# Start-up reordering in the DLRM tower kernel: first-pair turns, Gram blocks and picks on TensorE, table splitting and id conversion on VectorE

A Trainium2 kernel in raw Bass, reviewed for correctness before it was run.

## The reference

~~~python
import numpy as np
import jax
import jax.numpy as jnp
def _softmax(x, axis=-1):
    return jax.nn.softmax(x, axis=axis)
def _gelu(x):
    return jax.nn.gelu(x, approximate=True)
def _silu(x):
    return jax.nn.silu(x)
def _sigmoid(x):
    return jax.nn.sigmoid(x)
def _layernorm(x, axis=-1, eps=1e-05):
    m = jnp.mean(x, axis=axis, keepdims=True)
    v = jnp.var(x, axis=axis, keepdims=True)
    return (x - m) / jnp.sqrt(v + eps)
def _scatter_add(tgt, idx, src, axis=0):
    return tgt.at[idx].add(src)
def _segment_sum(src, seg, n):
    return jax.ops.segment_sum(src, seg, n)
kernel_name = 'mk_dlrm_tower_d1_rec_r8_011a5e'
def setup_inputs(seed: int=0):
    np.random.seed(seed)
    _w = jnp.asarray
    def _rec_inputs():
        import jax
        import jax.numpy as jnp
        _tk = jax.random.key(seed)
        ids = jnp.stack([jax.random.randint(jax.random.fold_in(_tk, 200 + f), (2048,), 0, v, jnp.int32) for f, v in enumerate([1000, 1250, 12500, 1250, 125000, 1250, 12500, 1000, 1000, 1250, 1000, 12500, 1250, 12500, 1000, 1250, 12500, 1000, 1000, 1000, 12500, 1250, 1000, 1000, 1250, 1000])], axis=1)
        tbl_0 = 0.05 * jax.random.normal(jax.random.fold_in(_tk, 500 + 0), (1000, 128), jnp.float32)
        tbl_1 = 0.05 * jax.random.normal(jax.random.fold_in(_tk, 500 + 1), (1250, 128), jnp.float32)
        tbl_2 = 0.05 * jax.random.normal(jax.random.fold_in(_tk, 500 + 2), (12500, 128), jnp.float32)
        tbl_3 = 0.05 * jax.random.normal(jax.random.fold_in(_tk, 500 + 3), (1250, 128), jnp.float32)
        tbl_4 = 0.05 * jax.random.normal(jax.random.fold_in(_tk, 500 + 4), (125000, 128), jnp.float32)
        tbl_5 = 0.05 * jax.random.normal(jax.random.fold_in(_tk, 500 + 5), (1250, 128), jnp.float32)
        tbl_6 = 0.05 * jax.random.normal(jax.random.fold_in(_tk, 500 + 6), (12500, 128), jnp.float32)
        tbl_7 = 0.05 * jax.random.normal(jax.random.fold_in(_tk, 500 + 7), (1000, 128), jnp.float32)
        tbl_8 = 0.05 * jax.random.normal(jax.random.fold_in(_tk, 500 + 8), (1000, 128), jnp.float32)
        tbl_9 = 0.05 * jax.random.normal(jax.random.fold_in(_tk, 500 + 9), (1250, 128), jnp.float32)
        tbl_10 = 0.05 * jax.random.normal(jax.random.fold_in(_tk, 500 + 10), (1000, 128), jnp.float32)
        tbl_11 = 0.05 * jax.random.normal(jax.random.fold_in(_tk, 500 + 11), (12500, 128), jnp.float32)
        tbl_12 = 0.05 * jax.random.normal(jax.random.fold_in(_tk, 500 + 12), (1250, 128), jnp.float32)
        tbl_13 = 0.05 * jax.random.normal(jax.random.fold_in(_tk, 500 + 13), (12500, 128), jnp.float32)
        tbl_14 = 0.05 * jax.random.normal(jax.random.fold_in(_tk, 500 + 14), (1000, 128), jnp.float32)
        tbl_15 = 0.05 * jax.random.normal(jax.random.fold_in(_tk, 500 + 15), (1250, 128), jnp.float32)
        tbl_16 = 0.05 * jax.random.normal(jax.random.fold_in(_tk, 500 + 16), (12500, 128), jnp.float32)
        tbl_17 = 0.05 * jax.random.normal(jax.random.fold_in(_tk, 500 + 17), (1000, 128), jnp.float32)
        tbl_18 = 0.05 * jax.random.normal(jax.random.fold_in(_tk, 500 + 18), (1000, 128), jnp.float32)
        tbl_19 = 0.05 * jax.random.normal(jax.random.fold_in(_tk, 500 + 19), (1000, 128), jnp.float32)
        tbl_20 = 0.05 * jax.random.normal(jax.random.fold_in(_tk, 500 + 20), (12500, 128), jnp.float32)
        tbl_21 = 0.05 * jax.random.normal(jax.random.fold_in(_tk, 500 + 21), (1250, 128), jnp.float32)
        tbl_22 = 0.05 * jax.random.normal(jax.random.fold_in(_tk, 500 + 22), (1000, 128), jnp.float32)
        tbl_23 = 0.05 * jax.random.normal(jax.random.fold_in(_tk, 500 + 23), (1000, 128), jnp.float32)
        tbl_24 = 0.05 * jax.random.normal(jax.random.fold_in(_tk, 500 + 24), (1250, 128), jnp.float32)
        tbl_25 = 0.05 * jax.random.normal(jax.random.fold_in(_tk, 500 + 25), (1000, 128), jnp.float32)
        _rk = jax.random.fold_in(_tk, 7)
        r_dense_output = -0.000520686 + 1.00062 * jax.random.normal(jax.random.fold_in(_rk, 101), (2048, 128), jnp.float32)
        W_top1 = 0.0405887 * jax.random.normal(jax.random.fold_in(_tk, 801), (607, 512), jnp.float32)
        W_top2 = 0.0441942 * jax.random.normal(jax.random.fold_in(_tk, 802), (512, 256), jnp.float32)
        W_top3 = 0.0625 * jax.random.normal(jax.random.fold_in(_tk, 803), (256, 1), jnp.float32)
        b_top1 = jnp.zeros((512,), jnp.float32)
        b_top2 = jnp.zeros((256,), jnp.float32)
        return (r_dense_output, ids, tbl_0, tbl_1, tbl_2, tbl_3, tbl_4, tbl_5, tbl_6, tbl_7, tbl_8, tbl_9, tbl_10, tbl_11, tbl_12, tbl_13, tbl_14, tbl_15, tbl_16, tbl_17, tbl_18, tbl_19, tbl_20, tbl_21, tbl_22, tbl_23, tbl_24, tbl_25, W_top1, b_top1, W_top2, b_top2, W_top3)
    r_dense_output, ids, tbl_0, tbl_1, tbl_2, tbl_3, tbl_4, tbl_5, tbl_6, tbl_7, tbl_8, tbl_9, tbl_10, tbl_11, tbl_12, tbl_13, tbl_14, tbl_15, tbl_16, tbl_17, tbl_18, tbl_19, tbl_20, tbl_21, tbl_22, tbl_23, tbl_24, tbl_25, W_top1, b_top1, W_top2, b_top2, W_top3 = _rec_inputs()
    def _L0_rec_setup():
        import jax, jax.numpy as jnp
        import numpy as np
        B, NUM_SPARSE, D = (2048, 26, 128)
        key = jax.random.key(seed)
        k1, k2 = jax.random.split(key)
        dense_output = jax.random.normal(k1, (B, D), dtype=jnp.float32)
        embeddings = jax.random.normal(k2, (B, NUM_SPARSE, D), dtype=jnp.float32)
        return {'dense_output': dense_output, 'embeddings': embeddings}
    _L0_rec_all = _L0_rec_setup()
    _L0_rec_in = {k: v for k, v in _L0_rec_all.items() if k in ()}
    del _L0_rec_all
    return {'r_dense_output': r_dense_output, 'ids': ids, 'tbl_0': tbl_0, 'tbl_1': tbl_1, 'tbl_2': tbl_2, 'tbl_3': tbl_3, 'tbl_4': tbl_4, 'tbl_5': tbl_5, 'tbl_6': tbl_6, 'tbl_7': tbl_7, 'tbl_8': tbl_8, 'tbl_9': tbl_9, 'tbl_10': tbl_10, 'tbl_11': tbl_11, 'tbl_12': tbl_12, 'tbl_13': tbl_13, 'tbl_14': tbl_14, 'tbl_15': tbl_15, 'tbl_16': tbl_16, 'tbl_17': tbl_17, 'tbl_18': tbl_18, 'tbl_19': tbl_19, 'tbl_20': tbl_20, 'tbl_21': tbl_21, 'tbl_22': tbl_22, 'tbl_23': tbl_23, 'tbl_24': tbl_24, 'tbl_25': tbl_25, 'W_top1': W_top1, 'b_top1': b_top1, 'W_top2': W_top2, 'b_top2': b_top2, 'W_top3': W_top3}
def reference(r_dense_output, ids, tbl_0, tbl_1, tbl_2, tbl_3, tbl_4, tbl_5, tbl_6, tbl_7, tbl_8, tbl_9, tbl_10, tbl_11, tbl_12, tbl_13, tbl_14, tbl_15, tbl_16, tbl_17, tbl_18, tbl_19, tbl_20, tbl_21, tbl_22, tbl_23, tbl_24, tbl_25, W_top1, b_top1, W_top2, b_top2, W_top3):
    import jax
    import jax.numpy as jnp
    def _L0_rec_ref(dense_output, embeddings):
        import jax, jax.numpy as jnp
        import numpy as np
        B, NUM_SPARSE, D = (2048, 26, 128)
        combined = jnp.concatenate([dense_output[:, None, :], embeddings], axis=1)
        interactions = jnp.einsum('bfd,bgd->bfg', combined, combined)
        F = combined.shape[1]
        iu, ju = jnp.triu_indices(F, k=1)
        interactions_flat = interactions[:, iu, ju]
        return jnp.concatenate([dense_output, interactions_flat], axis=1)
    e = jnp.stack([tbl_0[ids[:, 0]], tbl_1[ids[:, 1]], tbl_2[ids[:, 2]], tbl_3[ids[:, 3]], tbl_4[ids[:, 4]], tbl_5[ids[:, 5]], tbl_6[ids[:, 6]], tbl_7[ids[:, 7]], tbl_8[ids[:, 8]], tbl_9[ids[:, 9]], tbl_10[ids[:, 10]], tbl_11[ids[:, 11]], tbl_12[ids[:, 12]], tbl_13[ids[:, 13]], tbl_14[ids[:, 14]], tbl_15[ids[:, 15]], tbl_16[ids[:, 16]], tbl_17[ids[:, 17]], tbl_18[ids[:, 18]], tbl_19[ids[:, 19]], tbl_20[ids[:, 20]], tbl_21[ids[:, 21]], tbl_22[ids[:, 22]], tbl_23[ids[:, 23]], tbl_24[ids[:, 24]], tbl_25[ids[:, 25]]], axis=1)
    z = _L0_rec_ref(r_dense_output, e)
    z = z.reshape(z.shape[0], -1)
    h = jnp.concatenate([z, r_dense_output], axis=1)
    h = jnp.maximum(h @ W_top1 + b_top1, 0.0)
    h = jnp.maximum(h @ W_top2 + b_top2, 0.0)
    y = h @ W_top3
    return y
_drawn_inputs = setup_inputs
def setup_inputs(seed=0):
    import zlib
    import numpy as np
    out = dict(_drawn_inputs(seed))
    spreads = {'b_top1': (0.0, 0.1), 'b_top2': (0.0, 0.1)}
    factors = {}
    for name, (base, spread) in spreads.items():
        noise = np.random.default_rng([zlib.crc32(name.encode()), seed]).standard_normal(out[name].shape)
        drawn = base * np.exp(spread * noise) if base else spread * noise
        out[name] = jnp.asarray(drawn.astype(out[name].dtype))
    for name, factor in factors.items():
        out[name] = (out[name] * factor).astype(out[name].dtype)
    return out
~~~

## The kernel before

This version passed the check below.

~~~python
from contextlib import ExitStack
import concourse.bass as bass
from concourse import mybir
F32 = mybir.dt.float32
F32R = mybir.dt.float32r
U32 = mybir.dt.uint32
F16 = mybir.dt.float16
I32 = mybir.dt.int32
ALU = mybir.AluOpType
ACT = mybir.ActivationFunctionType
P = 128
D = 128
TABLE_ROWS = [1000, 1250, 12500, 1250, 125000, 1250, 12500, 1000, 1000, 1250, 1000, 12500, 1250,
              12500, 1000, 1250, 12500, 1000, 1000, 1000, 12500, 1250, 1000, 1000, 1250, 1000]
SELECTED = [0, 7, 8, 10, 14, 17, 18]
FETCHED = [f for f in range(len(TABLE_ROWS)) if f not in SELECTED]
SLOTS = [0] + [1 + f for f in SELECTED] + [1 + f for f in FETCHED]
LATE = SELECTED[5:]
F = len(SLOTS)
K_MAX = (F - 1) // 2
PAIRS = F * (F - 1) // 2
ZC = 3
ZK = PAIRS // ZC
SUB = 32
QUADS = P // SUB
GM = P - SUB + F
ROWS = 1000
CHUNKS = 8
CR = ROWS // CHUNKS
PARTS = 2
LEADING = 0xFFFFF000
STAGES = 4
RING = 3
NS = len(SELECTED)
NL = len(LATE)
NE = NS - NL
NF = len(FETCHED)
S0 = 1 + NS
GROUP_SIZES = [4, 4, 4, 4, 2, 1]
GROUPS = [(S0 + sum(GROUP_SIZES[:g]), S0 + sum(GROUP_SIZES[:g + 1])) for g in range(len(GROUP_SIZES))]
NG = len(GROUPS)
assert GROUPS[-1][1] == F
GRAMS = 4
GB = SUB // GRAMS
TURNS = NG + 1
SKIPPED = 2
BANKS = 2
def group_turn(i, u, g):
    if isinstance(i, int) and i == 0:
        return SKIPPED + u * NG + g
    return i * (2 * TURNS) + (u * TURNS + (g + 1 if g else 0))
def pairs_turn(i, u, last=False):
    return i * (2 * TURNS) + (2 * TURNS + u if last else (u + 2) * TURNS + 1)
def turn_bank(u, g, first):
    return group_turn(0, u, g) % BANKS if first else (u * TURNS + (g + 1 if g else 0)) % BANKS
def pairs_bank(u, last):
    return pairs_turn(0, u, last) % BANKS
def pair_rows():
    first = {}
    n = D
    for a in range(F):
        for b in range(a + 1, F):
            first[a, b] = n
            n += 1
    rows = []
    for k in range(1, K_MAX + 1):
        for f in range(F):
            a, b = SLOTS[f], SLOTS[(f + k) % F]
            rows.append(first[min(a, b), max(a, b)])
    return rows
def tower(nc, dense_t, ids_fetched, ids_selected, tables, w1_pairs, w1_dense, w2, w3, b1, b2, out):
    B = dense_t.shape[1]
    H1 = w1_dense.shape[2]
    H2 = w2.shape[1]
    C1 = H1 // P
    N = 2 * P
    NP = B // N
    ROW = CHUNKS * D
    assert (C1, GRAMS, NG, NS, NL) == (4, 4, 6, 7, 2)
    with ExitStack() as ctx:
        def sb(name, shape, dt):
            return ctx.enter_context(nc.sbuf_tensor(name, shape, dt))
        def psum(name, shape):
            return ctx.enter_context(nc.psum_tensor(name, shape, F32))
        def sem(name):
            return ctx.enter_context(nc.semaphore(name))
        ident = sb("ident", [P, P], F32)
        row_i = sb("row_i", [CR, 1], I32)
        row_id = sb("row_id", [CR, 1], F32)
        w1z = sb("w1z", [ZK, ZC, H1], F32)
        w1ab = sb("w1ab", [P, 2, H1], F32)
        w1d = sb("w1d", [P, H1], F32)
        w2s = sb("w2s", [P, C1, H2], F32)
        b1s = sb("b1s", [P, C1], F32)
        w3s = sb("w3s", [P, H2], F32)
        b2s = sb("b2s", [P, H2], F32)
        parts = sb("parts", [CR, NS, PARTS, ROW], F32R)
        idx = sb("idx", [P, 2, NF + NL], I32)
        late_rows = sb("late_rows", [P, 2, NL, D], F32)
        rows = sb("rows", [P, 2, NF, D], F32)
        ids_b = sb("ids_b", [CR, NS, N], I32)
        ids_s = sb("ids_s", [CR, NS, N], F16)
        onehot = sb("onehot", [CR, RING, CHUNKS, N], F32R)
        staged = sb("staged", [P, S0, N], F32)
        feat = sb("feat", [P, 2, P, SUB], F32)
        gram = sb("gram", [P, 2, F, SUB], F32)
        z = sb("z", [P, 2, F + K_MAX, SUB], F32)
        pairs = sb("pairs", [P, 2, K_MAX, F], F32)
        zt = sb("zt", [P, ZC + 1, N], F32)
        h1 = sb("h1", [P, C1, N], F32)
        h2 = sb("h2", [P, 2, H2], F32)
        h2w = sb("h2w", [P, 2, H2], F32)
        y = sb("y", [P, B // P], F32)
        yt = sb("yt", [B // P, P], F32)
        staging = feat[0:CR, 1, :, :].rearrange("p s f -> p (s f)")
        tables_s = [staging[:, k * ROW:(k + 1) * ROW] for k in range(STAGES)]
        leading = [z[0:CR, :, :, :].rearrange("p u g f -> p (u g f)")[:, k * ROW:(k + 1) * ROW]
                   for k in range(2)]
        turn_ps = psum("turn_ps", [P, 2, 512])
        gram_ps = psum("gram_ps", [P, 2, GB * P])
        pick_ps = psum("pick_ps", [P, 512])[:, 0:N]
        mlp_ps = psum("mlp_ps", [P, 512])[:, 0:N]
        ids_in = [sem(f"ids_in{u}") for u in range(2)]
        rows_in = [[sem(f"rows_in{u}_{g}") for g in range(NG)] for u in range(2)]
        late_in = [sem(f"late_in{u}") for u in range(2)]
        ids_b_in = sem("ids_b_in")
        staged_in = sem("staged_in")
        zt_in = sem("zt_in")
        table_in = [sem(f"table_in{o}") for o in range(NS)]
        w1z_in = sem("w1z_in")
        w1ab_in = sem("w1ab_in")
        mlp_in = sem("mlp_in")
        y_out = sem("y_out")
        pool_passed = sem("pool_passed")
        sp_passed = sem("sp_passed")
        ident_zero = sem("ident_zero")
        ident_done = sem("ident_done")
        row_i_done = sem("row_i_done")
        row_id_done = sem("row_id_done")
        feat_zero = sem("feat_zero")
        w1d_done = sem("w1d_done")
        leading_done = sem("leading_done")
        high_done = sem("high_done")
        low_done = sem("low_done")
        late_turned = sem("late_turned")
        late_taken = sem("late_taken")
        turned = sem("turned")
        turn_taken = sem("turn_taken")
        staged_taken = sem("staged_taken")
        ids_s_done = sem("ids_s_done")
        onehot_done = sem("onehot_done")
        picked = sem("picked")
        pick_taken = sem("pick_taken")
        grammed = sem("grammed")
        gram_taken = sem("gram_taken")
        z_done = sem("z_done")
        pairs_done = sem("pairs_done")
        hidden = sem("hidden")
        hidden_taken = sem("hidden_taken")
        second = sem("second")
        second_taken = sem("second_taken")
        scored = sem("scored")
        y_turned = sem("y_turned")
        yt_done = sem("yt_done")
        rows_free = TURNS * 2
        def columns(half):
            return slice(0, N) if half is None else slice(half * P, (half + 1) * P)
        block = ctx.enter_context(nc.Block())
        @block.sync
        def _(sp):
            def load_ids(i, u):
                sp.dma_start(idx[:, u, :], ids_fetched[bass.ds(i * N + u * P, P), :])\
                    .then_inc(ids_in[u], 16)
            def load_ids_b(i):
                sp.dma_start(ids_b[:, :, :], ids_selected[:, bass.ds(i * N, N)]
                             .rearrange("(a t) n -> a t n", a=1).to_broadcast([CR, NS, N]))\
                    .then_inc(ids_b_in, 16)
            def load_dense(i):
                sp.dma_start(staged[:, 0, :], dense_t[:, bass.ds(i * N, N)]).then_inc(staged_in, 16)
            def load_zt(i):
                sp.dma_start(zt[:, ZC, :], dense_t[:, bass.ds(i * N, N)]).then_inc(zt_in, 16)
            def load_table(o):
                sp.dma_start(tables_s[o % STAGES], tables[SELECTED[o]].rearrange("(r c) d -> r (c d)", c=CHUNKS))\
                    .then_inc(table_in[o], 16)
            load_ids(0, 0)
            load_table(0)
            load_ids_b(0)
            load_table(1)
            load_ids(0, 1)
            for o in range(2, STAGES):
                load_table(o)
            load_dense(0)
            load_zt(0)
            for o in range(STAGES, NS):
                sp.wait_ge(low_done, o - STAGES + 1)
                load_table(o)
            sp.wait_ge(ids_s_done, 1)
            load_ids_b(1)
            last_group = 16 * (GROUPS[-1][1] - GROUPS[-1][0])
            def next_ids(i, u):
                sp.wait_ge(rows_in[u][NG - 1], i * last_group + last_group)
                sp.sem_inc(sp_passed, 1)
                load_ids(i + 1, u)
            def next_dense(i):
                sp.wait_ge(staged_taken, i * 2 + 2)
                sp.sem_inc(sp_passed, 1)
                load_dense(i + 1)
            def next_ids_b(i):
                sp.wait_ge(ids_s_done, i + 2)
                sp.sem_inc(sp_passed, 1)
                load_ids_b(i + 2)
            def pair(i):
                next_ids(i, 0)
                next_dense(i)
                next_ids(i, 1)
                sp.wait_ge(hidden, i * C1)
                sp.sem_inc(sp_passed, 1)
                load_zt(i)
            def after_rows(i, u, g):
                sp.wait_ge(rows_in[u][g], (i + 1) * 16 * (GROUPS[g][1] - GROUPS[g][0]))
            def load_w1z(c):
                sp.dma_start(w1z[:, c, :], w1_pairs[c * ZK:(c + 1) * ZK, :]).then_inc(w1z_in, 16)
            def load_w2(half):
                c = slice(half * C1 // 2, (half + 1) * C1 // 2)
                sp.dma_start(w2s[:, c, :], w2.rearrange("(c k) n -> k c n", c=C1)[:, c, :]).then_inc(mlp_in, 16)
            next_ids(0, 0)
            next_dense(0)
            after_rows(0, 1, 0)
            load_w1z(0)
            after_rows(0, 1, 1)
            load_w1z(1)
            after_rows(0, 1, 2)
            load_w1z(2)
            next_ids(0, 1)
            sp.dma_start(w1ab[:, 0, :], w1_dense[0]).then_inc(w1ab_in, 16)
            after_rows(1, 0, 0)
            sp.dma_start(w1ab[:, 1, :], w1_dense[1]).then_inc(w1ab_in, 16)
            after_rows(1, 0, 1)
            load_w2(0)
            sp.dma_start(b1s[:, :], b1).then_inc(mlp_in, 16)
            after_rows(1, 0, 2)
            load_w2(1)
            after_rows(1, 0, 3)
            sp.dma_start(w3s[:, :], w3.to_broadcast([P, H2])).then_inc(mlp_in, 16)
            sp.dma_start(b2s[:, :], b2.to_broadcast([P, H2])).then_inc(mlp_in, 16)
            next_ids_b(0)
            with sp.Fori(1, NP - 2) as i:
                pair(i)
                next_ids_b(i)
            pair(NP - 2)
            sp.wait_ge(hidden, (NP - 1) * C1)
            load_zt(NP - 1)
            sp.wait_ge(yt_done, 1)
            sp.dma_start(out.rearrange("(t p) a -> t (p a)", p=P), yt[:, :]).then_inc(y_out, 16)
            sp.wait_ge(y_out, 16)
        @block.gpsimd
        def _(pool):
            pool.memset(ident[:, :], 0.0).then_inc(ident_zero, 1)
            pool.wait_ge(ident_zero, 1)
            pool.affine_select(out=ident[:, :], in_=ident[:, :], compare_op=ALU.not_equal, fill=1.0,
                               base=0, pattern=[[-1, P]], channel_multiplier=1).then_inc(ident_done, 1)
            pool.iota(row_i[:, :], pattern=[[0, 1]], base=0, channel_multiplier=CHUNKS)\
                .then_inc(row_i_done, 1)
            def fetch(to, u, n, table, landed):
                pool.indirect_dma_start(to, None, tables[table],
                                        bass.IndirectOffsetOnAxis(ap=idx[:, u, n:n + 1], axis=0))\
                    .then_inc(landed, 16)
            def fetch_tile(i, u, first=False, last=False):
                pool.wait_ge(ids_in[u], i * 16 + 16)
                if not first and not last:
                    pool.sem_inc(pool_passed, 1)
                if last:
                    for n in range(NL):
                        fetch(late_rows[:, u, n, :], u, NF + n, LATE[n], late_in[u])
                for g, (a, b) in enumerate(GROUPS):
                    if not first:
                        pool.wait_ge(turned, i * (2 * TURNS) + (u * TURNS + g + SKIPPED + 1))
                        if not last:
                            pool.sem_inc(pool_passed, 1)
                    for s in range(a, b):
                        fetch(rows[:, u, s - S0, :], u, s - S0, FETCHED[s - S0], rows_in[u][g])
            for u in range(2):
                fetch_tile(0, u, first=True)
            with pool.Fori(1, NP - 1) as i:
                for u in range(2):
                    fetch_tile(i, u)
            for u in range(2):
                fetch_tile(NP - 1, u, last=True)
        @block.tensor
        def _(pe):
            def turn_rows(i, u, g, first=False):
                a, b = GROUPS[g]
                bank = turn_bank(u, g, first)
                pe.wait_ge(rows_in[u][g], i * (16 * (b - a)) + 16 * (b - a))
                pe.wait_ge(turn_taken, group_turn(i, u, g) + 1)
                for s in range(a, b):
                    t = pe.transpose(turn_ps[:, bank, (s - a) * P:(s - a + 1) * P],
                                     rows[:, u, s - S0, :], ident[:, :])
                t.then_inc(turned, 1)
            def gram_blocks(i, u, c, last=False):
                if c == 0:
                    pe.wait_ge(turn_taken, group_turn(i, u, NG - 1) + (BANKS + 1))
                    pe.wait_ge(staged_taken, i * 2 + (u + 1))
                    if last:
                        pe.wait_ge(late_taken, u + 1)
                pe.wait_ge(gram_taken, i * (2 * GRAMS) + (u * GRAMS + c + 1))
                for k in range(GB):
                    j = c * GB + k
                    m = pe.matmul(gram_ps[0:GM, c % 2, k * P:k * P + QUADS * F]
                                  .rearrange("p (s g) -> p s g", s=QUADS),
                                  feat[:, u, j * QUADS:(j + 1) * QUADS, :].rearrange("d s f -> d (s f)")[:, 0:GM],
                                  feat[:, u, j * QUADS:(j + 1) * QUADS, 0:F],
                                  start=True, stop=True)
                m.then_inc(grammed, 1)
            def turn_pairs(i, u, last=False):
                pe.wait_ge(pairs_done, i * 2 + (u + 1))
                pe.wait_ge(turn_taken, pairs_turn(i, u, last) + 1)
                flat = pairs[:, u, :, :].rearrange("p k f -> p (k f)")
                for c in range(ZC):
                    t = pe.transpose(turn_ps[0:ZK, pairs_bank(u, last), c * P:(c + 1) * P],
                                     flat[:, c * ZK:(c + 1) * ZK], ident[:, :])
                t.then_inc(turned, 1)
            def pick(i, o):
                pe.wait_ge(onehot_done, i * NS + (o + 1))
                pe.wait_ge(pick_taken, i * NS + (o + 1))
                for c in range(CHUNKS):
                    for q in range(PARTS):
                        m = pe.matmul(pick_ps, parts[:, o, q, c * D:(c + 1) * D],
                                      onehot[:, o % RING, c, :], start=(c == 0 and q == 0),
                                      stop=(c == CHUNKS - 1 and q == PARTS - 1))
                m.then_inc(picked, 1)
            def layer1(i, n, ps=mlp_ps, half=None, last=False):
                x = columns(half)
                if n == 0:
                    pe.wait_ge(turn_taken, pairs_turn(i, 0 if half == 0 else 1, last) + (BANKS + 1))
                    pe.wait_ge(zt_in, i * 16 + 16)
                for c in range(ZC):
                    pe.matmul(ps[:, x], w1z[:, c, n * P:(n + 1) * P], zt[0:ZK, c, x],
                              start=(c == 0), stop=False)
                pe.matmul(ps[:, x], w1d[:, n * P:(n + 1) * P], zt[:, ZC, x],
                          start=False, stop=True).then_inc(hidden, 1)
            def layer1_in_turn(i, n):
                if n == 0:
                    pe.wait_ge(second_taken, i * 2 + 1)
                else:
                    pe.wait_ge(hidden_taken, i * C1 + n)
                layer1(i, n)
            def layer2(i, u, ps=mlp_ps):
                for c in range(C1):
                    m = pe.matmul(ps, h1[:, c, u * P:(u + 1) * P], w2s[:, c, :],
                                  start=(c == 0), stop=(c == C1 - 1))
                m.then_inc(second, 1)
            def layer2_in_turn(i, u):
                if u == 0:
                    pe.wait_ge(hidden_taken, i * C1 + C1)
                else:
                    pe.wait_ge(second_taken, i * 2 + 2)
                layer2(i, u)
            def turn_late(u):
                pe.wait_ge(late_in[u], 16 * NL)
                if u == 0:
                    pe.wait_ge(pick_taken, (NP - 1) * NS + (NE + 1))
                else:
                    pe.wait_ge(late_taken, u)
                for n in range(NL):
                    t = pe.transpose(pick_ps[:, n * P:(n + 1) * P], late_rows[:, u, n, :], ident[:, :])
                t.then_inc(late_turned, 1)
            pe.sem_inc(turned, rows_free + SKIPPED)
            pe.wait_ge(ident_done, 1)
            for o in range(NS):
                if o < NG:
                    turn_rows(0, 0, o, first=True)
                pe.wait_ge(high_done, o + 1)
                pe.wait_ge(low_done, o + 1)
                pick(0, o)
            def pair(i, before_last=False):
                gram_blocks(i, 0, 0)
                turn_rows(i, 1, 0)
                gram_blocks(i, 0, 1)
                turn_pairs(i - 1, 1)
                turn_rows(i, 1, 1)
                gram_blocks(i, 0, 2)
                layer1_in_turn(i - 1, 0)
                turn_rows(i, 1, 2)
                gram_blocks(i, 0, 3)
                layer1_in_turn(i - 1, 1)
                turn_rows(i, 1, 3)
                pick(i + 1, 0)
                layer1_in_turn(i - 1, 2)
                turn_rows(i, 1, 4)
                pick(i + 1, 1)
                turn_rows(i, 1, 5)
                layer1_in_turn(i - 1, 3)
                gram_blocks(i, 1, 0)
                pick(i + 1, 2)
                turn_rows(i + 1, 0, 0)
                gram_blocks(i, 1, 1)
                turn_pairs(i, 0)
                pick(i + 1, 3)
                turn_rows(i + 1, 0, 1)
                gram_blocks(i, 1, 2)
                pick(i + 1, 4)
                layer2_in_turn(i - 1, 0)
                turn_rows(i + 1, 0, 2)
                gram_blocks(i, 1, 3)
                if not before_last:
                    pick(i + 1, 5)
                turn_rows(i + 1, 0, 3)
                if before_last:
                    turn_late(0)
                turn_rows(i + 1, 0, 4)
                if not before_last:
                    pick(i + 1, 6)
                turn_rows(i + 1, 0, 5)
                layer2_in_turn(i - 1, 1)
            gram_blocks(0, 0, 0)
            turn_rows(0, 1, 0, first=True)
            gram_blocks(0, 0, 1)
            turn_rows(0, 1, 1, first=True)
            pick(1, 0)
            gram_blocks(0, 0, 2)
            turn_rows(0, 1, 2, first=True)
            pick(1, 1)
            gram_blocks(0, 0, 3)
            turn_rows(0, 1, 3, first=True)
            pick(1, 2)
            turn_rows(0, 1, 4, first=True)
            pick(1, 3)
            turn_rows(0, 1, 5, first=True)
            pick(1, 4)
            gram_blocks(0, 1, 0)
            turn_rows(1, 0, 0)
            gram_blocks(0, 1, 1)
            pick(1, 5)
            turn_pairs(0, 0)
            turn_rows(1, 0, 1)
            gram_blocks(0, 1, 2)
            pick(1, 6)
            turn_rows(1, 0, 2)
            gram_blocks(0, 1, 3)
            turn_rows(1, 0, 3)
            turn_rows(1, 0, 4)
            turn_rows(1, 0, 5)
            pe.wait_ge(w1z_in, 16 * ZC)
            pe.wait_ge(w1d_done, 1)
            pe.wait_ge(mlp_in, 80)
            with pe.Fori(1, NP - 2) as i:
                pair(i)
            pair(NP - 2, before_last=True)
            i = NP - 1
            gram_blocks(i, 0, 0, last=True)
            turn_rows(i, 1, 0)
            gram_blocks(i, 0, 1)
            turn_pairs(i - 1, 1)
            turn_rows(i, 1, 1)
            gram_blocks(i, 0, 2)
            turn_late(1)
            pe.wait_ge(second_taken, (i - 1) * 2 + 1)
            layer1(i - 1, 0)
            turn_rows(i, 1, 2)
            gram_blocks(i, 0, 3)
            pe.wait_ge(late_taken, 2)
            layer1(i - 1, 1, ps=pick_ps)
            turn_rows(i, 1, 3)
            pe.wait_ge(hidden_taken, (i - 1) * C1 + 1)
            layer1(i - 1, 2)
            pe.wait_ge(hidden_taken, (i - 1) * C1 + 2)
            layer1(i - 1, 3, ps=pick_ps)
            turn_rows(i, 1, 4)
            turn_rows(i, 1, 5)
            pe.wait_ge(hidden_taken, (i - 1) * C1 + C1)
            layer2(i - 1, 0)
            layer2(i - 1, 1, ps=pick_ps)
            gram_blocks(i, 1, 0, last=True)
            gram_blocks(i, 1, 1)
            turn_pairs(i, 0, last=True)
            gram_blocks(i, 1, 2)
            gram_blocks(i, 1, 3)
            pe.wait_ge(second_taken, i * 2)
            layer1(i, 0, half=0, last=True)
            pe.wait_ge(second_taken, i * 2 + 1)
            layer1(i, 1, ps=pick_ps, half=0)
            pe.wait_ge(hidden_taken, i * C1 + 1)
            layer1(i, 2, half=0)
            pe.wait_ge(hidden_taken, i * C1 + 2)
            layer1(i, 3, ps=pick_ps, half=0)
            turn_pairs(i, 1, last=True)
            pe.wait_ge(hidden_taken, i * C1 + C1)
            layer2(i, 0)
            layer1(i, 0, ps=pick_ps, half=1, last=True)
            pe.wait_ge(second_taken, i * 2 + 2)
            layer1(i, 1, half=1)
            pe.wait_ge(hidden_taken, (i + 1) * C1 + 1)
            layer1(i, 2, ps=pick_ps, half=1)
            pe.wait_ge(hidden_taken, (i + 1) * C1 + 2)
            layer1(i, 3, half=1)
            pe.wait_ge(hidden_taken, (i + 1) * C1 + C1)
            layer2(i, 1, ps=pick_ps)
            pe.wait_ge(scored, NP * 2)
            pe.transpose(mlp_ps[0:B // P, 0:P], y[:, :], ident[:, :]).then_inc(y_turned, 1)
        @block.vector
        def _(dve):
            def convert_ids(i):
                dve.wait_ge(ids_b_in, i * 16 + 16)
                dve.tensor_scalar(ids_s[:, :, :], ids_b[:, :, :], row_id[:, 0:1], None, ALU.subtract)\
                    .then_inc(ids_s_done, 1)
            def make_onehot(i, o, first=False):
                dve.wait_ge(ids_s_done, i + 1)
                if o >= RING:
                    dve.wait_ge(picked, i * NS + (o - RING + 1))
                elif not first:
                    before = max(k for k in range(NS) if k % RING == o)
                    dve.wait_ge(picked, i * NS - (NS - before - 1))
                for c in range(CHUNKS):
                    t = dve.tensor_scalar(onehot[:, o % RING, c, :], ids_s[:, o, :], float(c),
                                          None, ALU.is_equal)
                t.then_inc(onehot_done, 1)
            def cut_leading(o, table, to):
                dve.wait_ge(table_in[o], 16)
                dve.tensor_scalar(to.bitcast(U32), table.bitcast(U32), LEADING, None, ALU.bitwise_and)\
                    .then_inc(leading_done, 1)
            def make_low(o, table, cut):
                dve.wait_ge(leading_done, o + 1)
                dve.tensor_tensor(parts[:, o, 1, :], table, cut, ALU.subtract).then_inc(low_done, 1)
            def place_late(u):
                dve.wait_ge(late_turned, u + 1)
                dve.tensor_copy(feat[:, u, :, S0 - NL:S0].rearrange("d p s -> d s p"),
                                pick_ps[:, 0:NL * P].rearrange("d (s p) -> d s p", p=P)).then_inc(late_taken, 1)
            def place_staged(i, u, last=False):
                slots = S0 - NL if last else S0
                dve.wait_ge(pick_taken, i * NS + (slots - 1 + 1))
                dve.wait_ge(staged_in, i * 16 + 16)
                dve.tensor_copy(feat[:, u, :, 0:slots].rearrange("d p s -> d s p"),
                                staged[:, 0:slots, u * P:(u + 1) * P]).then_inc(staged_taken, 1)
            def place_rows(i, u, g, first=False):
                a, b = GROUPS[g]
                dve.wait_ge(turned, group_turn(i, u, g) + (rows_free + 1))
                dve.tensor_copy(feat[:, u, :, a:b].rearrange("d p s -> d s p"),
                                turn_ps[:, turn_bank(u, g, first), 0:(b - a) * P]
                                .rearrange("d (s p) -> d s p", p=P)).then_inc(turn_taken, 1)
            def make_z(i, u):
                dve.wait_ge(gram_taken, i * (2 * GRAMS) + ((u + 1) * GRAMS + 2))
                dve.transpose(z[:, u, 0:F, :], gram[:, u, :, :])
                dve.transpose(z[:, u, F:F + K_MAX, :], gram[:, u, 0:K_MAX, :]).then_inc(z_done, 1)
                dve.wait_ge(z_done, i * 2 + (u + 3))
                flat = z[:, u, :, :].rearrange("p g f -> p (g f)")
                diagonals = bass.AP(flat.tensor, flat.offset + SUB,
                                    [list(flat.ap[0]), [SUB, K_MAX], [SUB + 1, F]])
                dve.tensor_copy(pairs[:, u, :, :], diagonals).then_inc(pairs_done, 1)
            def place_pairs(i, u, last=False):
                dve.wait_ge(turned, pairs_turn(i, u, last) + (rows_free + 1))
                dve.tensor_copy(zt[0:ZK, 0:ZC, u * P:(u + 1) * P].rearrange("k c (j s) -> k c s j", s=QUADS),
                                turn_ps[0:ZK, pairs_bank(u, last), 0:ZC * P]
                                .rearrange("k (c s j) -> k c s j", c=ZC, s=QUADS))\
                    .then_inc(turn_taken, 1)
            dve.sem_inc(turn_taken, BANKS + SKIPPED)
            dve.memset(feat[:, 0, :, F:SUB], 0.0).then_inc(feat_zero, 1)
            for u in range(2):
                dve.memset(gram[:, u, :, :], 0.0).then_inc(z_done, 1)
            dve.wait_ge(row_i_done, 1)
            dve.tensor_copy(row_id[:, :], row_i[:, :]).then_inc(row_id_done, 1)
            dve.wait_ge(row_id_done, 1)
            for o in range(NS):
                if o >= 2:
                    dve.wait_ge(high_done, o - 1)
                cut_leading(o, tables_s[o % STAGES], leading[o % 2])
                if o == 0:
                    convert_ids(0)
                make_onehot(0, o, first=True)
                make_low(o, tables_s[o % STAGES], leading[o % 2])
            place_staged(0, 0)
            dve.memset(feat[:, 1, :, F:SUB], 0.0).then_inc(feat_zero, 1)
            def score(i, u, ps=mlp_ps):
                dve.wait_ge(second, i * 2 + (u + 1))
                dve.tensor_tensor(h2[:, u, :], ps, b2s[:, :], ALU.add).then_inc(second_taken, 1)
                dve.wait_ge(second_taken, i * 2 + (u + 2))
                dve.scalar_tensor_tensor(h2w[:, u, :], h2[:, u, :], 0.0, w3s[:, :], ALU.max, ALU.mult,
                                         accum_out=y[:, bass.ds(i * 2 + u, 1)]).then_inc(scored, 1)
            def pair(i, before_last=False):
                place_rows(i, 1, 0)
                place_staged(i, 1)
                place_pairs(i - 1, 1)
                place_rows(i, 1, 1)
                convert_ids(i + 1)
                make_onehot(i + 1, 0)
                place_rows(i, 1, 2)
                make_onehot(i + 1, 1)
                place_rows(i, 1, 3)
                make_onehot(i + 1, 2)
                make_z(i, 0)
                place_rows(i, 1, 4)
                place_rows(i, 1, 5)
                make_onehot(i + 1, 3)
                place_rows(i + 1, 0, 0)
                make_onehot(i + 1, 4)
                place_pairs(i, 0)
                place_rows(i + 1, 0, 1)
                if not before_last:
                    make_onehot(i + 1, 5)
                place_rows(i + 1, 0, 2)
                score(i - 1, 0)
                if not before_last:
                    make_onehot(i + 1, 6)
                place_rows(i + 1, 0, 3)
                if before_last:
                    place_late(0)
                place_rows(i + 1, 0, 4)
                place_rows(i + 1, 0, 5)
                place_staged(i + 1, 0, last=before_last)
                make_z(i, 1)
                score(i - 1, 1)
            dve.sem_inc(second_taken, 1)
            place_staged(0, 1)
            convert_ids(1)
            place_rows(0, 1, 0, first=True)
            make_onehot(1, 0)
            place_rows(0, 1, 1, first=True)
            make_onehot(1, 1)
            place_rows(0, 1, 2, first=True)
            make_onehot(1, 2)
            place_rows(0, 1, 3, first=True)
            make_onehot(1, 3)
            place_rows(0, 1, 4, first=True)
            make_onehot(1, 4)
            place_rows(0, 1, 5, first=True)
            make_onehot(1, 5)
            make_z(0, 0)
            place_rows(1, 0, 0)
            make_onehot(1, 6)
            place_pairs(0, 0)
            place_rows(1, 0, 1)
            place_rows(1, 0, 2)
            dve.wait_ge(w1ab_in, 32)
            dve.tensor_tensor(w1d[:, :], w1ab[:, 0, :], w1ab[:, 1, :], ALU.add).then_inc(w1d_done, 1)
            place_rows(1, 0, 3)
            place_rows(1, 0, 4)
            place_rows(1, 0, 5)
            place_staged(1, 0)
            make_z(0, 1)
            dve.wait_ge(mlp_in, 80)
            with dve.Fori(1, NP - 2) as i:
                pair(i)
            pair(NP - 2, before_last=True)
            i = NP - 1
            place_staged(i, 1, last=True)
            place_rows(i, 1, 0)
            place_pairs(i - 1, 1)
            place_rows(i, 1, 1)
            place_late(1)
            place_rows(i, 1, 2)
            place_rows(i, 1, 3)
            make_z(i, 0)
            place_rows(i, 1, 4)
            place_rows(i, 1, 5)
            score(i - 1, 0)
            score(i - 1, 1, ps=pick_ps)
            place_pairs(i, 0, last=True)
            make_z(i, 1)
            place_pairs(i, 1, last=True)
            score(i, 0)
            score(i, 1, ps=pick_ps)
            dve.wait_ge(y_turned, 1)
            dve.tensor_copy(yt[:, :], mlp_ps[0:B // P, 0:P]).then_inc(yt_done, 1)
        @block.scalar
        def _(act):
            def keep_grams(i, u, c):
                if c == 0:
                    act.wait_ge(z_done, i * 2 + (u + 1))
                act.wait_ge(grammed, i * (2 * GRAMS) + (u * GRAMS + c + 1))
                blocks = gram_ps[:, c % 2, :].rearrange("p (j x) -> p j x", j=GB)
                for s in range(QUADS):
                    q = slice(s * SUB, s * SUB + F)
                    t = act.activation(gram[q, u, :, c * GB:(c + 1) * GB].rearrange("p g j -> p j g"),
                                       blocks[q, :, s * F:(s + 1) * F], ACT.Copy)
                t.then_inc(gram_taken, 1)
            def place_first_rows(g):
                a, b = GROUPS[g]
                act.wait_ge(turned, group_turn(0, 0, g) + (rows_free + 1))
                act.activation(feat[:, 0, :, a:b].rearrange("d p s -> d s p"),
                               turn_ps[:, turn_bank(0, g, True), 0:(b - a) * P]
                               .rearrange("d (s p) -> d s p", p=P), ACT.Copy).then_inc(turn_taken, 1)
            def keep_pick(i, o):
                act.wait_ge(picked, i * NS + (o + 1))
                act.activation(staged[:, 1 + o, :], pick_ps, ACT.Copy).then_inc(pick_taken, 1)
            def keep_hidden(i, n, ps=mlp_ps, half=None):
                x = columns(half)
                act.wait_ge(hidden, i * C1 + (n + 1 + (C1 if half == 1 else 0)))
                act.activation(h1[:, n, x], ps[:, x], ACT.Relu, bias=b1s[:, n:n + 1]).then_inc(hidden_taken, 1)
            def make_high(o, cut):
                act.wait_ge(leading_done, o + 1)
                act.activation(parts[:, o, 0, :], cut, ACT.Copy).then_inc(high_done, 1)
            act.sem_inc(gram_taken, 2)
            act.sem_inc(pick_taken, 1)
            for o in range(NS):
                make_high(o, leading[o % 2])
                if o > 0:
                    keep_pick(0, o - 1)
                    place_first_rows(o - 1)
            keep_pick(0, NS - 1)
            def pair(i, before_last=False):
                keep_grams(i, 0, 0)
                keep_grams(i, 0, 1)
                keep_grams(i, 0, 2)
                keep_hidden(i - 1, 0)
                keep_grams(i, 0, 3)
                keep_hidden(i - 1, 1)
                act.wait_ge(staged_taken, i * 2 + 2)
                keep_pick(i + 1, 0)
                keep_hidden(i - 1, 2)
                keep_pick(i + 1, 1)
                keep_hidden(i - 1, 3)
                keep_grams(i, 1, 0)
                keep_pick(i + 1, 2)
                keep_grams(i, 1, 1)
                keep_pick(i + 1, 3)
                keep_grams(i, 1, 2)
                keep_pick(i + 1, 4)
                keep_grams(i, 1, 3)
                if not before_last:
                    keep_pick(i + 1, 5)
                    keep_pick(i + 1, 6)
            keep_grams(0, 0, 0)
            keep_grams(0, 0, 1)
            act.wait_ge(staged_taken, 2)
            keep_pick(1, 0)
            keep_grams(0, 0, 2)
            keep_pick(1, 1)
            keep_grams(0, 0, 3)
            keep_pick(1, 2)
            keep_pick(1, 3)
            keep_pick(1, 4)
            keep_grams(0, 1, 0)
            keep_grams(0, 1, 1)
            keep_pick(1, 5)
            keep_grams(0, 1, 2)
            keep_pick(1, 6)
            keep_grams(0, 1, 3)
            act.wait_ge(mlp_in, 80)
            with act.Fori(1, NP - 2) as i:
                pair(i)
            pair(NP - 2, before_last=True)
            i = NP - 1
            keep_grams(i, 0, 0)
            keep_grams(i, 0, 1)
            keep_grams(i, 0, 2)
            keep_hidden(i - 1, 0)
            keep_grams(i, 0, 3)
            keep_hidden(i - 1, 1, ps=pick_ps)
            keep_hidden(i - 1, 2)
            keep_hidden(i - 1, 3, ps=pick_ps)
            for c in range(GRAMS):
                keep_grams(i, 1, c)
            for half in range(2):
                for n in range(C1):
                    keep_hidden(i, n, ps=pick_ps if (n + half) % 2 else mlp_ps, half=half)
def kernel(**inputs):
    import numpy as np
    import concourse.bacc as bacc
    from concourse.bass_utils import run_bass_kernel_spmd as run
    a = {k: np.asarray(v) for k, v in inputs.items()}
    ids, w1 = a["ids"], a["W_top1"]
    arrays = {
        "dense_t": a["r_dense_output"].T,
        "ids_fetched": ids[:, FETCHED + LATE],
        "ids_selected": ids[:, SELECTED].T,
        "w1_pairs": w1[pair_rows()],
        "w1_dense": np.stack([w1[:D], w1[D + PAIRS:]]),
        "w2": a["W_top2"],
        "w3": a["W_top3"].reshape(1, -1),
        "b1": a["b_top1"].reshape(-1, P).T,
        "b2": a["b_top2"].reshape(1, -1),
    }
    arrays |= {f"tbl_{f}": a[f"tbl_{f}"] for f in range(len(TABLE_ROWS))}
    arrays = {k: np.ascontiguousarray(v) for k, v in arrays.items()}
    nc = bacc.Bacc("TRN2", target_bir_lowering=False, num_devices=1)
    ap = {k: nc.dram_tensor(k, v.shape, mybir.dt.from_np(v.dtype), kind="ExternalInput").ap()
          for k, v in arrays.items()}
    out = nc.dram_tensor("y_out_dram", (ids.shape[0], 1), F32, kind="ExternalOutput").ap()
    tower(nc, ap["dense_t"], ap["ids_fetched"], ap["ids_selected"],
          [ap[f"tbl_{f}"] for f in range(len(TABLE_ROWS))], ap["w1_pairs"], ap["w1_dense"],
          ap["w2"], ap["w3"], ap["b1"], ap["b2"], out)
    return run(nc, [arrays], core_ids=[0]).results[0]["y_out_dram"]
~~~

## The change

The change tightens the unrolled prologue so that engines idle less before the steady loop. TensorE turns the first row group of the second tile before the first Gram block. At the end of the prologue it issues the remaining turns of the next pair ahead of the last Gram block. VectorE produces the low part of the first table at once, so its staging slot is released earlier, and converts the next pair's ids while the last picks are still running.

~~~diff
--- before.py
+++ after.py
@@ -412,10 +412,10 @@
                 if not before_last:
                     pick(i + 1, 6)
                 turn_rows(i + 1, 0, 5)
                 layer2_in_turn(i - 1, 1)
+            turn_rows(0, 1, 0, first=True)
             gram_blocks(0, 0, 0)
-            turn_rows(0, 1, 0, first=True)
             gram_blocks(0, 0, 1)
             turn_rows(0, 1, 1, first=True)
             pick(1, 0)
             gram_blocks(0, 0, 2)
@@ -434,14 +434,14 @@
             pick(1, 5)
             turn_pairs(0, 0)
             turn_rows(1, 0, 1)
             gram_blocks(0, 1, 2)
+            turn_rows(1, 0, 2)
             pick(1, 6)
-            turn_rows(1, 0, 2)
-            gram_blocks(0, 1, 3)
             turn_rows(1, 0, 3)
             turn_rows(1, 0, 4)
             turn_rows(1, 0, 5)
+            gram_blocks(0, 1, 3)
             pe.wait_ge(w1z_in, 16 * ZC)
             pe.wait_ge(w1d_done, 1)
             pe.wait_ge(mlp_in, 80)
             with pe.Fori(1, NP - 2) as i:
@@ -564,11 +564,14 @@
                 if o >= 2:
                     dve.wait_ge(high_done, o - 1)
                 cut_leading(o, tables_s[o % STAGES], leading[o % 2])
                 if o == 0:
+                    make_low(o, tables_s[o % STAGES], leading[o % 2])
                     convert_ids(0)
                 make_onehot(0, o, first=True)
-                make_low(o, tables_s[o % STAGES], leading[o % 2])
+                if o > 0:
+                    make_low(o, tables_s[o % STAGES], leading[o % 2])
+            convert_ids(1)
             place_staged(0, 0)
             dve.memset(feat[:, 1, :, F:SUB], 0.0).then_inc(feat_zero, 1)
             def score(i, u, ps=mlp_ps):
                 dve.wait_ge(second, i * 2 + (u + 1))
@@ -610,9 +613,8 @@
                 make_z(i, 1)
                 score(i - 1, 1)
             dve.sem_inc(second_taken, 1)
             place_staged(0, 1)
-            convert_ids(1)
             place_rows(0, 1, 0, first=True)
             make_onehot(1, 0)
             place_rows(0, 1, 1, first=True)
             make_onehot(1, 1)
~~~

## The check

The check is the build for the chip, then a run in the instruction-level simulator with its race detector on. The run must end, and the outputs must be finite and agree with the reference within bounds. The ways it can end:

A. it passes
B. a data race: two accesses to the same memory (SBUF, PSUM or DRAM) that nothing orders, a PSUM bank conflict among them
C. a semaphore race: a wait that different increments can meet, or an increment or clear that is not ordered with a wait and can change what the wait sees
D. deadlock or hang: instructions wait on each other for ever, whether the build finds the cycle, the simulator stops, or the run times out
E. NaN or inf turns up in an output or on the way
F. wrong values: finite, but they differ from the reference by more than the check allows
G. a read of memory that was never written or still holds another tile's data, or an access out of bounds
H. the build refuses the kernel: no space, an operand or instruction that the hardware rules do not allow, or a check of the builder such as low-precision accumulation
I. the chip stops the program with an error

## The review, before the run

**`turn_taken`, now shared across two engines at one wait.** It starts at 4 from `dve.sem_inc(turn_taken, BANKS + SKIPPED)`.
- `turn_rows(0, 1, 0, first=True)` has turn number 8 and waits for 9, which is five ACT takes (groups 0 to 4). Its bank is 0, last read for group 4, so the bank is free. Group 5 sits in bank 1.
- `gram_blocks(0, 0, 0)` waits for 7+3 = 10, meant to be ACT's sixth take. With the turn moved ahead, DVE's `place_rows(0, 1, 0)` also increments this semaphore and could stand in for ACT's take.
- It cannot. DVE reaches that instruction only after `place_staged(0, 0)`, which waits for `pick_taken` >= 8, i.e. `keep_pick(0, 6)`. ACT issues `keep_pick(0, NS - 1)` after `place_first_rows(5)`, so the sixth take precedes DVE's first.
- The Gram block also waits for `staged_taken` >= 1, which orders group 5 of `feat` by the same chain.

**`turned`.** The order of turns on PE is unchanged, so every `turned` count for ACT, DVE and GpSimd keeps its meaning. The moved turn makes it 16+7 = 23, which is what `place_rows(0, 1, 0)` awaits. GpSimd's reuse of `rows` is unaffected.

**End of the prologue.** Turns 17 to 20 wait for 18 to 21, which are the takes of turns 15 to 18.
- Turn 20 needs `place_rows(1, 0, 3)`, which follows DVE's wait on `w1ab_in`. Besides waits that earlier work meets, such as `staged_taken` >= 2, SP's second `w1ab` load needs only row group (1,0,0), so there is no cycle.
- DVE needs the delayed `gram_blocks(0, 1, 3)` only in `make_z(0, 1)`, after all those takes. `place_staged(1, 0)` needs `keep_pick(1, 6)`, which ACT does before `keep_grams(0, 1, 3)`.
- That Gram block waits for `gram_taken` >= 8, six keeps, so its half of `gram_ps` has been read. `feat[:, 1]` is next written after turn 21, which PE issues later.
- `pick(1, 6)` needs 14 one-hots and `pick_taken` 14; both are supplied by earlier work.

**Early `make_low(0)`.** It still waits for `leading_done` >= 1. `low_done` 1 releases staging slot 0 only after `cut_leading(0)` and `make_low(0)` have read it. PE still waits separately for `onehot_done`. The reuse of `leading[0]` at o=2 is covered by `make_low(1)` waiting for `leading_done` >= 2.

**Early `convert_ids(1)`: the place of least trust.**
- It waits for `ids_b_in` >= 32. SP issues that load after `low_done` 3 and `ids_s_done` 1, both signalled by earlier DVE work, so there is no deadlock. `ids_b` is not overwritten before the first conversion has read it.
- It overwrites `ids_s`, which `make_onehot(0, 6)` has just read. Previously the `pick_taken` wait stood between them; now no semaphore does. The wait in `make_low(6)` covers `cut_leading(6)`, which comes before those reads.
- This is write-after-read on one in-order engine, with a 1024-column `make_low(6)` in between. The Trainium skill's VectorE page reports stale data for same-engine read-after-write, not for this direction, and says one intervening op removes even that. Values are right.
- The remaining risk is a detector that demands a semaphore for same-engine write-after-read. The old code offers no uncovered example either way.
- The true read-after-write, `make_onehot(1, 0)`, waits for `ids_s_done` >= 2. SP's later `next_ids_b(0)` waits for 2 as well.

**Other checks.** The `feat[:, 1]` memset still follows `place_staged(0, 0)`, so table staging is finished. Shapes, dtypes, PSUM banks and arithmetic are untouched. Steady loop and tail start from the same totals: turn 20 as the last row turn, 8 grams and 14 picks.

Chances: A 66%, B 20%, C 7%, D 3%, E 0.5%, F 1.5%, G 1%, H 0.5%, I 0.5%.

Forecast: A

## The result

The version failed with a data race.

~~~text
RaceCondition: Single-core race (core 0)
WRITE(ids_s) without proper synchronization with prior op READ(ids_s) which is DVE instruction #74, but this WRITE is only synchronized with DVE instructions through #66.
Prior Instruction I-2098 : DVE TensorScalarPtr out=[dt.float32r@onehot_set+1792:[[6144, 125], [1, 256]]] in=[dt.float16@ids_s_set+1536:[[1792, 125], [1, 256]], 7] op0=AluOpType.is_equal reverse0=False op1=AluOpType.bypass reverse1=False apply_transpose=False is_tensor_scalar_addr=False is_scalar_tensor_tensor=False is_tensor_tensor_scan=False negate_second_output=False  update:S[onehot_done]++1
Current Instruction I-2102 : DVE TensorScalarPtr wait:S[ids_b_in]>=32 out=[dt.float16@ids_s_set:[[1792, 125], [1, 1792]]] in=[dt.int32@ids_b_set:[[1792, 125], [1, 1792]], dt.float32@row_id_set:[[1, 125], [1, 1]]] op0=AluOpType.subtract reverse0=False op1=AluOpType.bypass reverse1=False apply_transpose=False is_tensor_scalar_addr=False is_scalar_tensor_tensor=False is_tensor_tensor_scan=False negate_second_output=False  update:S[ids_s_done]++1
~~~

## The repair

A later version passed the same check. Against the failing version:

~~~diff
--- before.py
+++ after.py
@@ -570,6 +570,7 @@
                 make_onehot(0, o, first=True)
                 if o > 0:
                     make_low(o, tables_s[o % STAGES], leading[o % 2])
+            dve.wait_ge(onehot_done, NS)
             convert_ids(1)
             place_staged(0, 0)
             dve.memset(feat[:, 1, :, F:SUB], 0.0).then_inc(feat_zero, 1)
~~~

## Why

The fault is the new place of `convert_ids(1)`, directly after the loop over the seven selected tables. It overwrites all of `ids_s`. The last readers of the old contents are the eight `is_equal` instructions of `make_onehot(0, 6)`, on the same engine. No wait between them covers those reads.

The message identifies the two instructions. The prior read is at `ids_s_set+1536`, and 1536 = 6 × 256, so o = 6. Its output is at `onehot_set+1792`, which is ring slot 6 % 3 = 0 with c = 7, since 7 × 256 = 1792. The immediate 7 agrees. The current write covers 1792 = 7 × 256 elements and carries `S[ids_b_in]>=32`, so it is `convert_ids(1)`.

The numbers can be counted out if only engine instructions count, starting from 1.
- Three memsets and the `row_id` copy are #1 to #4.
- Trip o = 0 has eleven instructions, #5 to #15: the cut, the low part, the conversion and eight one-hots.
- Each later trip has ten: one cut, eight one-hots and one low part.
- Trip o = 6 therefore starts at #66 with `cut_leading(6)`. Its one-hots are #67 to #74 and `make_low(6)` is #75.

The engine's last wait on its own progress is in `make_low`: `dve.wait_ge(leading_done, o + 1)`. At o = 6 it asks for 7, which `cut_leading(6)` supplies. That is #66, the "through #66" of the message. The wait on `ids_b_in` adds nothing later: SP issues that load after `low_done` 3 (`make_low(2)`, #35) and `ids_s_done` 1 (`convert_ids(0)`, #7). Reads #67 to #74 are thus unordered against the write.

Before the change, `place_staged(0, 0)` and `place_staged(0, 1)` came first. Their wait for `pick_taken` >= 8 needs `keep_pick(0, 6)`, which needs `pick(0, 6)`, which waits for `onehot_done` >= 7. That chain ordered the reads before the conversion as a side effect. The steady loop keeps it, because `place_staged(i, 1)` precedes `convert_ids(i + 1)`.

The repair is one line, `dve.wait_ge(onehot_done, NS)`, before `convert_ids(1)`. NS is 7. Only DVE increments `onehot_done`, once per `make_onehot`, on the c = 7 instruction. Seven is therefore the completion of #74. The wait cannot deadlock, since all seven increments belong to earlier DVE instructions. It adds a true completion edge between the last read and the write, so it is a cure under the detector's rule and not a mask.

The other parts of the change remain in the version that passed: the moved turns, the moved Gram blocks, `turn_rows(1, 0, 2)` now ahead of `pick(1, 6)`, and the early `make_low(0)`. They have nothing to do with this failure.

The evidence does not settle what the failing version would have output, because the detector stopped it. Restoring the old place of `convert_ids(1)` while keeping the other moves should also remove the race; not run.

## On a chip

Harm is not shown, and probably only the checker objects: both instructions are on the in-order Vector engine, with the 1024-column `make_low(6)` between them. The Trainium skill's VectorE page measures stale data for a same-engine read-after-write without a semaphore, and says one intervening op removes it. It gives no measurement for a write overtaking an earlier instruction's reads, so safety on the chip is an inference.

## The review in hindsight

The review found the cause and chose another letter. It named early `convert_ids(1)` as the place of least trust, wrote "Previously the `pick_taken` wait stood between them; now no semaphore does", and saw that the wait in `make_low(6)` reaches no later than `cut_leading(6)`. That is exactly what the tool reported.

Nothing in the evidence contradicts "Values are right"; the step that went wrong is letting it decide the forecast, together with "The old code offers no uncovered example either way". The first answers a question about the chip, from measurements of stale reads, while the check includes a race detector that tracks which completions a wait proves. The review named that detector as the remaining risk and gave B 20%, but still took program order and an intervening op as likelier to satisfy it, with nothing to support that.

The second treats the lack of a precedent as neutral. In the version before the change every conversion after the first came behind a `place_staged`, whose `pick_taken` wait covers the one-hots. The review itself had cleared the reuse of `leading[0]` by finding a covering wait in `make_low(1)`. The same test applied to `ids_s` had no covering wait, and that should have outweighed the in-order argument.

Its other checks, on `turn_taken`, `turned`, the Gram blocks and early `make_low(0)`, are consistent with the repaired version, which keeps those moves and passes.

## What to carry to other kernels

When an instruction that overwrites a buffer is moved earlier on its own engine, list the last readers of that buffer and find a wait that proves their completion. Here the race detector did not accept program order, nor an instruction in between, for a same-engine write-after-read. A wait written for another purpose, such as `pick_taken` in `place_staged`, may have been the only edge, so check what each move takes the instruction out from behind. Here a wait on `onehot_done`, which the last reader already increments, at the count that needs that reader's own increment, restored the order the detector asked for.
